# A change to a kernel

A Trainium2 kernel in Tile. Each change is traced through the code before it is run; then its result is given, and at the end why.

## The kernel

This version passes the check below.

~~~python
import itertools
import math
from contextlib import ExitStack
import concourse.bass as bass
import concourse.tile as tile
from concourse import mybir
from concourse._compat import with_exitstack
F32 = mybir.dt.float32
BF16 = mybir.dt.bfloat16
I32 = mybir.dt.int32
U8 = mybir.dt.uint8
U16 = mybir.dt.uint16
F8 = mybir.dt.float8e4
AF = mybir.ActivationFunctionType
ALU = mybir.AluOpType
AX = mybir.AxisListType
PSUM = bass.MemoryType.PSUM
P = 128
LN2_HI, LN2_LO = 0.693359375, -2.12194440e-4
TWO_PI_1 = 6434.0 / 2.0**10
TWO_PI_2 = 2.0 * math.pi - TWO_PI_1
FP8_MAX = 448.0
EXP_POLY = (1.0, 0.5, 0.16666533052921295, 0.04166724160313606, 0.008367542177438736, 0.0013863727217540145)
def exp_exact(nc, pool, out, x, shape):
    k = pool.tile(shape, I32, name="ex_k")
    nc.vector.tensor_scalar(k, x, 1.0 / math.log(2.0), None, ALU.mult)
    r = pool.tile(shape, F32, name="ex_r")
    nc.vector.scalar_tensor_tensor(r, k, -LN2_HI, x, ALU.mult, ALU.add)
    nc.vector.scalar_tensor_tensor(r, k, -LN2_LO, r, ALU.mult, ALU.add)
    p = pool.tile(shape, F32, name="ex_p")
    nc.vector.tensor_scalar(p, r, EXP_POLY[-1], None, ALU.mult)
    for c in EXP_POLY[-2::-1]:
        nc.vector.scalar_tensor_tensor(p, p, c, r, ALU.add, ALU.mult)
    b = pool.tile(shape, F32, name="ex_b")
    nc.vector.tensor_scalar(b, k, 127.0, 0.0, ALU.add, ALU.max)
    bits = pool.tile(shape, I32, name="ex_bits")
    nc.vector.tensor_scalar(bits, b, 255.0, 2.0**23, ALU.min, ALU.mult)
    nc.vector.scalar_tensor_tensor(out, p, 1.0, bits.bitcast(F32), ALU.add, ALU.mult)
def less_turns(nc, out, k, x):
    yield nc.vector.tensor_scalar(k, x, 0.5 / math.pi, None, ALU.mult)
    for o, c in ((x, TWO_PI_1), (out, TWO_PI_2)):
        yield nc.vector.scalar_tensor_tensor(o, k, -c, x, ALU.mult, ALU.add)
@with_exitstack
def ssm_fp8_ffn(
    ctx: ExitStack,
    tc: tile.TileContext,
    xT: bass.AP,
    lens: bass.AP,
    ssm: bass.AP,
    gateT: bass.AP,
    upT: bass.AP,
    downT: bass.AP,
    scales: bass.AP,
    outT: bass.AP,
):
    nc = tc.nc
    L, H, B = xT.shape
    N = ssm.shape[0] // 2
    I = gateT.shape[1]
    LC = L // P
    IC = (I + P - 1) // P
    IP = IC * P
    NA, NB = 16, 32
    HG = 4
    T = HG * B
    G = H // HG
    assert 2 * N == P and B == P and NA * NB == L and H % HG == 0
    const = ctx.enter_context(tc.tile_pool(name="const", bufs=1))
    xp = ctx.enter_context(tc.tile_pool(name="xp", bufs=3))
    dram = ctx.enter_context(tc.tile_pool(name="dram", bufs=1, space=bass.MemoryType.DRAM))
    sm = const.tile([P, 6, H], F32, name="sm")
    nc.sync.dma_start(sm, ssm)
    AT = [0, 2, 1, 3]
    def add_chunks(xg):
        xs = xp.tile([P, T], F32, name="xs", bufs=1)
        nc.vector.tensor_add(xs, xg[:, AT[0], :], xg[:, AT[1], :])
        return xs
    def load_x(g):
        xg = xp.tile([P, LC, T], F32, name="xg")
        nc.sync.dma_start(
            xg.rearrange("p c (h b) -> p c h b", b=B),
            xT[:, g * HG : (g + 1) * HG, :].rearrange("(c p) h b -> p c h b", p=P),
        )
        return xg
    sc = const.tile([P, 6], F32, name="sc")
    nc.sync.dma_start(sc, scales.to_broadcast([P, 6]))
    len_i = const.tile([P, B], I32, name="len_i")
    nc.sync.dma_start(len_i, lens.to_broadcast([P, B]))
    x0 = load_x(0)
    gw = const.tile([P, LC, IP], F32, name="gw")
    uw = const.tile([P, LC, IP], F32, name="uw")
    dw = const.tile([P, IC, L], F32, name="dw")
    FI = I // P
    def load_gate_up(w, src, i0, i1, queue=nc.sync):
        return queue.dma_start(w[:, :, i0:i1], src[:, i0:i1].rearrange("(c p) i -> p c i", p=P))
    def load_down():
        done = nc.scalar.dma_start(dw[:, 0:FI, :], downT[0 : FI * P, :].rearrange("(c p) l -> p c l", p=P))
        if IP > I:
            done = nc.scalar.dma_start(dw[0 : I - FI * P, FI, :], downT[FI * P :, :])
        return done
    IH = 6 * P
    load_gate_up(gw, gateT, 0, IH)
    ps = ctx.enter_context(tc.tile_pool(name="ps", bufs=2, space=PSUM))
    kg = ctx.enter_context(tc.tile_pool(name="kg", bufs=1))
    HB = 512 // NB
    batches = [(0, HG), (HG, HB), (HB, H)]
    NC = NA + 1
    NK = NC + NB
    RB, RZ = 2 * P // NB, P // NB
    NR = 2 * RB + NA
    KP = (NR + RZ) * NB
    kpads = [dram.tile([h1 - h0, KP], F32, name=f"kpad{n}") for n, (h0, h1) in enumerate(batches)]
    kts = [kg.tile([NR + RZ, h1 - h0, NB], F32, name=f"kt{n}") for n, (h0, h1) in enumerate(batches)]
    spare = kg.tile([P, 1], F32, name="spare")
    warm = kg.tile([P, 1], F32, name="warm")
    nc.gpsimd.memset(warm, 0.0)
    still = kg.tile([P, 512], BF16, name="still")
    nc.gpsimd.memset(still, 0.0)
    idx_i = kg.tile([P, NK], I32, name="idx_i")
    nc.gpsimd.iota(idx_i[:, 0:NA], pattern=[[-NB, NA]], base=NB * (NA - 1), channel_multiplier=0)
    nc.gpsimd.iota(idx_i[:, NC:], pattern=[[-1, NB]], base=NB - 1, channel_multiplier=0)
    idx = kg.tile([P, NK], F32, name="idx")
    nc.gpsimd.tensor_copy(idx[:, 0:NA], idx_i[:, 0:NA])
    nc.gpsimd.tensor_copy(idx[:, NC:], idx_i[:, NC:])
    nc.gpsimd.memset(idx[:, NA:NC], 0.5)
    sign = kg.tile([P, 1], F32, name="sign")
    nc.gpsimd.memset(sign[0:N], 1.0)
    nc.gpsimd.memset(sign[N:P], -1.0)
    half_pi = kg.tile([P, 1], F32, name="half_pi")
    nc.gpsimd.memset(half_pi, math.pi / 2)
    upper = kg.tile([P, 1], F32, name="upper")
    nc.gpsimd.memset(upper[0:N], math.pi / 2)
    nc.gpsimd.memset(upper[N:P], 0.0)
    last = kg.tile([1, NR], F32, name="last")
    nc.gpsimd.memset(last, 0.0)
    nc.gpsimd.memset(last[:, NR - 1 :], 1.0)
    gas = [kg.tile([P, w, NR], F32, name=f"ga{n}") for n, w in enumerate((HG, HB))]
    nc.gpsimd.memset(kts[0], 0.0)
    def table(func, ready):
        return nc.scalar.activation(spare, ready, func)
    def after(done):
        return tc.issue_after(done.ins)
    exp_there = table(AF.Exp, warm)
    SH = [P, H]
    def small(name, shape=SH):
        return kg.tile(shape, F32, name=name)
    aim, ca, cb = sm[:, 2, :], sm[:, 3, :], sm[:, 4, :]
    den, a2, U, V = small("den"), small("a2"), small("U"), small("V")
    sa, ta, tb = small("sa"), small("ta"), small("tb")
    signs_there = nc.scalar.activation(sa, ca, AF.Copy, scale=sign)
    with after(signs_there):
        square_there = nc.scalar.activation(a2, aim, AF.Square)
    nc.gpsimd.tensor_mul(U, cb, aim)
    parts_there = nc.gpsimd.tensor_mul(V, sa, aim)
    ex = small("ex", [P, 2, H])
    exp_exact(nc, kg, ex, sm[:, 0:2, :], [P, 2, H])
    dt, are = ex[:, 0, :], ex[:, 1, :]
    wim, wre = small("wim"), small("wre")
    wre_there = nc.vector.scalar_tensor_tensor(wre, are, -1.0, dt, ALU.mult, ALU.mult)
    with after(wre_there):
        nc.vector.tensor_mul(wim, aim, dt)
    def keep_busy(n, there=None):
        nothing = ps.tile([P, 512], F32, name="nothing", tag="gp")
        if there is not None:
            nc.tensor.matmul(nothing[0:NA, 0:NB], idx[:, 0:NA], there, start=True, stop=True)
        for _ in range(n):
            nc.tensor.matmul(nothing, still[:, 0:P], still, start=True, stop=True)
    keep_busy(14)
    keep_busy(12, wim)
    class Powers:
        def __init__(self, n):
            self.n, (self.h0, self.h1) = n, batches[n]
            self.hs = slice(self.h0, self.h1)
            self.H = self.h1 - self.h0
        def tile(self, name, w, shared=True, dtype=F32):
            m = "" if self.n and shared else str(self.n)
            hs = HB if self.n else self.H
            return kg.tile([P, hs, w], dtype, name=name + m, tag=name + m)[:, 0 : self.H, :]
        def angles(self):
            S = [P, self.H, NK]
            ph = self.tile("ph", NK)
            made = nc.vector.tensor_mul(ph, wim[:, self.hs].unsqueeze(2).to_broadcast(S), idx.unsqueeze(1).to_broadcast(S))
            self.ang = self.tile("ang", NC + NK)
            self.cos, self.sin, self.zb = (
                self.ang[:, :, c0:c1] for c0, c1 in ((0, NC), (NC, 2 * NC), (2 * NC, NC + NK))
            )
            yield made
            for done in less_turns(nc, self.ang[:, :, NC:], self.tile("turns", NK, dtype=I32), ph):
                yield done
            for o, r in ((self.cos, self.sin), (self.zb[0:N], self.zb[0:N])):
                yield nc.vector.scalar_tensor_tensor(o, r, -1.0, r, ALU.mult, ALU.min)
        def magnitudes(self):
            self.mag = self.tile("mag", NK, False)
            for h in range(self.h0, self.h1):
                done = nc.scalar.activation(
                    self.mag[:, h - self.h0, :], idx, AF.Exp, scale=wre[:, h : h + 1]
                )
            with after(done):
                return table(AF.Silu, self.mag[:, 0, 0:1])
        def sines(self, between=lambda: None):
            nc.scalar.activation(self.sin, self.sin, AF.Sin)
            done = nc.scalar.activation(self.cos, self.cos, AF.Sin, bias=half_pi)
            with after(done):
                done = between() or done
            with after(done):
                return nc.scalar.activation(self.zb, self.zb, AF.Sin, bias=upper)
        def coefficients(self):
            sin, cos = self.sin[:, :, NA], self.cos[:, :, NA]
            u, v = U[:, self.hs], V[:, self.hs]
            cm1, sw, e, ere, eim, t1, t2, self.al, self.be = (
                self.tile(name, 1)[:, :, 0] for name in ("cm1", "sw", "e1", "ere", "eim", "t1", "t2", "al", "be")
            )
            yield nc.vector.scalar_tensor_tensor(e, self.mag[:, :, NK - 2], 1.0, th[:, self.hs], ALU.add, ALU.mult)
            yield nc.vector.scalar_tensor_tensor(cm1, sin, -2.0, sin, ALU.mult, ALU.mult)
            yield nc.vector.scalar_tensor_tensor(sw, sin, 2.0, cos, ALU.mult, ALU.mult)
            yield nc.vector.scalar_tensor_tensor(ere, cm1, 1.0, e, ALU.add, ALU.mult)
            yield nc.vector.scalar_tensor_tensor(eim, e, 1.0, sw, ALU.add, ALU.mult)
            yield nc.vector.tensor_add(ere, ere, cm1)
            yield nc.vector.tensor_mul(t1, v, eim)
            yield nc.vector.tensor_mul(t2, u, eim)
            yield nc.vector.tensor_mul(self.al, u, ere)
            yield nc.vector.tensor_mul(self.be, v, ere)
            yield nc.vector.tensor_add(self.al, self.al, t1)
            yield nc.vector.tensor_sub(self.be, self.be, t2)
        def products(self):
            S2, S = [P, self.H, 2, NC], [P, self.H, NA]
            za = self.ang[:, :, 0 : 2 * NC].rearrange("p h (s a) -> p h s a", s=2)
            yield nc.vector.tensor_mul(za, za, self.mag[:, :, 0:NC].unsqueeze(2).to_broadcast(S2))
            yield nc.vector.tensor_mul(self.zb, self.zb, self.mag[:, :, NC:])
            cos, sin = self.cos[:, :, 0:NA], self.sin[:, :, 0:NA]
            yield nc.vector.tensor_mul(cos, cos, self.al.unsqueeze(2).to_broadcast(S))
            yield nc.vector.tensor_mul(sin, sin, self.be.unsqueeze(2).to_broadcast(S))
            ga = self.ga = gas[min(self.n, 1)][:, 0 : self.H, :]
            k0 = 2 * RB
            yield nc.vector.tensor_add(ga[:, :, k0:], sin, cos)
            def pair(c0, step):
                a = ga[:, :, c0 : c0 + RB]
                return bass.AP(a.tensor, a.offset, [*a.ap[:-1], [step, 2], a.ap[-1]])
            yield nc.vector.tensor_sub(pair(0, RB), pair(k0, RB), pair(k0 + RZ, 0))
        def response(self, behind=None):
            kp = ps.tile([NR, self.H, NB], F32, name="kp", tag="dp")
            for j in range(self.H):
                nc.tensor.matmul(kp[:, j, :], self.ga[:, j, :], self.zb[:, j, :], start=j == 0, stop=False)
            done = nc.tensor.matmul(kp[:, :, NB - 1], last, sm[0:1, 5, self.hs], start=False, stop=True)
            kt = kts[self.n]
            with after(behind) if behind else ExitStack():
                copied = nc.vector.tensor_copy(kt[0:NR], kp)
            nc.sync.dma_start(kpads[self.n].rearrange("h (a b) -> a h b", b=NB), kt)
            return done, copied
    first = Powers(0)
    *_, turned = first.angles()
    th = small("th")
    with after(exp_there), after(square_there):
        silu_there = first.magnitudes()
    with after(silu_there):
        first_sines = first.sines(lambda: nc.scalar.activation(th, wre, AF.Tanh, scale=0.5))
    keep_busy(8, first.sin[:, :, 0:8])
    with after(parts_there):
        nc.gpsimd.tensor_mul(den, are, are)
        nc.gpsimd.tensor_add(den, den, a2)
        nc.gpsimd.tensor_mul(ta, sa, are)
        nc.gpsimd.tensor_mul(tb, cb, are)
        nc.gpsimd.tensor_sub(U, U, ta)
        coeffs_there = nc.gpsimd.tensor_add(V, V, tb)
    with after(turned):
        nc.vector.reciprocal(den, den)
        nc.vector.scalar_tensor_tensor(U, U, 2.0, den, ALU.mult, ALU.mult)
        nc.vector.scalar_tensor_tensor(V, V, 2.0, den, ALU.mult, ALU.mult)
    *_, first_done = *first.coefficients(), *first.products()
    done, copied = first.response()
    with after(done):
        keep_busy(22)
    inv = const.tile([P, 3], F32, name="inv")
    nsc = const.tile([P, 3], F32, name="nsc")
    psc = const.tile([P, 2], F32, name="psc")
    same = const.tile([P, 1], F32, name="same")
    with after(first_done):
        nc.vector.reciprocal(inv, sc[:, 3:6])
        nc.vector.scalar_tensor_tensor(nsc, sc[:, 0:3], -1.0, sc[:, 3:6], ALU.mult, ALU.mult)
        nc.vector.tensor_mul(nsc[:, 1:2], nsc[:, 1:2], inv[:, 2:3])
        nc.vector.tensor_scalar(psc, nsc[:, 0:2], -1.0, None, ALU.mult)
        nc.vector.tensor_tensor(same, sc[:, 3:4], sc[:, 4:5], ALU.is_equal)
    ngate, nup, ndown = nsc[:, 0:1], nsc[:, 1:2], nsc[:, 2:3]
    pgate, pup = psc[:, 0:1], psc[:, 1:2]
    len_f = const.tile([P, B], F32, name="len_f")
    with after(coeffs_there):
        nc.gpsimd.tensor_copy(len_f, len_i)
        row_i = const.tile([P, LC], I32, name="row_i")
        nc.gpsimd.iota(row_i, pattern=[[P, LC]], base=P - 1, channel_multiplier=-1)
        row_f = const.tile([P, LC], F32, name="row_f")
        nc.gpsimd.tensor_copy(row_f, row_i)
    def build_mask(m, value):
        for c in range(LC):
            done = nc.gpsimd.tensor_scalar(m[:, AT[c], :], len_f, row_f[:, c : c + 1], value, ALU.is_gt, ALU.mult)
        return done
    mask = const.tile([P, LC, B], U8, name="mask")
    all_bits = const.tile([P, 1], F32, name="all_bits")
    with after(first_done):
        nc.vector.memset(all_bits, 255.0)
    with after(copied):
        xs0 = add_chunks(x0)
    with after(build_mask(mask, all_bits)):
        for kt in kts[1:]:
            nc.gpsimd.memset(kt, 0.0)
        if IP > I:
            nc.gpsimd.memset(gw[:, :, I:], 0.0)
            nc.gpsimd.memset(uw[:, :, I:], 0.0)
            nc.gpsimd.memset(dw[I - FI * P :, FI, :], 0.0)
    shared = [const.tile([P, 2, B], F32, name=f"shared{n}") for n in range(HG)]
    with after(coeffs_there):
        for t in shared:
            nc.gpsimd.memset(t[:, 0, :], 0.0)
    chk = ctx.enter_context(tc.tile_pool(name="chk", bufs=1))
    def toeplitz(pool, h):
        st = pool.tile([P, 5, P], F32, name="st")
        n = next(n for n, (_, h1) in enumerate(batches) if h < h1)
        kpad, at = kpads[n], kpads[n].offset + (h - batches[n][0]) * KP
        done = nc.sync.dma_start(st[:, 2:5, :], bass.AP(kpad.tensor, at + 5 * P, [[1, P], [1, 3 * P]]))
        done = nc.sync.dma_start(st[:, 0:2, :], bass.AP(kpad.tensor, at, [[1, P], [2 * P, 2], [1, P]]))
        return st, done
    def convolve(st, xg, xs, j, scale, before=None):
        b = slice(j * B, (j + 1) * B)
        k3, k2, K2, K1, K0 = (st[:, n, :] for n in range(5))
        sp = ps.tile([P, B], F32, name="sp", tag="gp")
        nc.tensor.matmul(sp, K2, xs[:, b], start=True, stop=True)
        t = shared[j]
        with after(before) if before else ExitStack():
            nc.scalar.activation(t[:, 1, :], sp, AF.Copy, scale=scale)
        cp = ps.tile([P, LC, B], F32, name="cp")
        nc.tensor.matmul(cp, K0, xg[:, :, b], start=True, stop=False)
        nc.tensor.matmul(cp[:, 2:4, :], K1, xg[:, 0:2, b], start=False, stop=False)
        nc.tensor.matmul(cp[:, 1, :], k2, xg[:, 2, b], start=False, stop=False)
        done = nc.tensor.matmul(cp[:, 3, :], k3, xg[:, 0, b], start=False, stop=True)
        return cp, t, done
    def pairs(y):
        return y.rearrange("p (k c) b -> p k c b", k=2)
    def twice(t):
        return t.unsqueeze(1).to_broadcast([P, 2, 2, B])
    BATCH = 2
    firsts = [0, *range(1, IC - 2, BATCH), IC - 2, IC - 1, IC]
    NB_Q = len(firsts) - 1
    fin = chk.tile([P, G], F32, name="fin")
    big = chk.tile([P, G * NB_Q], F32, name="big")
    low = chk.tile([P, 2 * LC + IC], F32, name="low")
    with after(coeffs_there):
        nc.gpsimd.memset(low, 0.0)
    any_bad = chk.tile([1, 1], I32, name="any_bad")
    ones = chk.tile([P, 1], F32, name="ones")
    with after(coeffs_there):
        nc.gpsimd.memset(ones, 1.0)
    def low_halves(pool):
        n = 0
        for w in (gw, uw, dw):
            F = w.shape[2]
            for c in range(w.shape[1]):
                junk = pool.tile([P, LC * T], BF16, name="junk", bufs=1)
                nc.scalar.activation(
                    junk[:, 0:F], w.bitcast(U16)[:, c, 0 : 2 * F : 2], AF.Copy, accum_out=low[:, n : n + 1]
                )
                n += 1
                yield
    def verdict():
        nf, nb, nl = fin.shape[1], big.shape[1], low.shape[1]
        ok = chk.tile([P, nf + nb + nl + 1], F32, name="ok")
        nc.vector.tensor_scalar(ok[:, 0:nf], fin, 3.0e38, None, ALU.is_lt)
        nc.vector.tensor_scalar(ok[:, nf : nf + nb], big, 3.0e38, None, ALU.is_lt)
        nc.vector.tensor_scalar(ok[:, nf + nb : nf + nb + nl], low, 0.0, None, ALU.is_equal)
        nc.vector.tensor_copy(ok[:, nf + nb + nl :], same)
        bad = chk.tile([P, 1], F32, name="bad")
        nc.vector.tensor_reduce(bad, ok, AX.X, ALU.min)
        nc.vector.tensor_scalar(bad, bad, -1.0, 1.0, ALU.mult, ALU.add)
        bp = ps.tile([1, 1], F32, name="bp", tag="cp")
        nc.tensor.matmul(bp, ones, bad, start=True, stop=True)
        nc.vector.tensor_scalar(any_bad, bp, 0.0, None, ALU.is_gt)
    def narrow():
        with ExitStack() as arm:
            stp = arm.enter_context(tc.tile_pool(name="stp", bufs=4))
            yp = arm.enter_context(tc.tile_pool(name="yp", bufs=2))
            hp = arm.enter_context(tc.tile_pool(name="hp", bufs=2))
            vp = arm.enter_context(tc.tile_pool(name="vp", bufs=3))
            op = arm.enter_context(tc.tile_pool(name="op", bufs=6))
            gm, um, dm = (w.bitcast(BF16)[:, :, 1::2] for w in (gw, uw, dw))
            def conv(g, q, j, xg, xs, before):
                st, loaded = toeplitz(stp, g * HG + j)
                cp, t, convolved = convolve(st, xg, xs, j, inv[:, 0:1], before)
                nc.vector.scalar_tensor_tensor(
                    pairs(q[:, :, j * B : (j + 1) * B]),
                    pairs(cp),
                    inv[:, 0:1],
                    twice(t),
                    ALU.mult,
                    ALU.add,
                    saturate=False,
                )
                words = q.bitcast(I32)[:, :, j * B // 4 : (j + 1) * B // 4]
                made = nc.vector.tensor_tensor(words, words, mask.bitcast(I32), ALU.bitwise_and)
                if j == HG - 1:
                    junk = vp.tile([P, LC * T], BF16, name="junk", bufs=1)
                    nc.scalar.activation(
                        junk, q.rearrange("p c t -> p (c t)"), AF.Abs, accum_out=fin[:, g : g + 1]
                    )
                return convolved, made, loaded
            def quantise(out, v, acc):
                m = vp.tile([P, BATCH * T], BF16, name="m")
                F = v.shape[1]
                done = nc.scalar.activation(
                    m[:, 0:F], v, AF.Abs, scale=2.0**20 * (1.0 + 2.0**-6), accum_out=acc
                )
                nc.vector.scalar_tensor_tensor(v, m[:, 0:F], 1.5 * 2.0**14, v, ALU.max, ALU.add)
                nc.vector.scalar_tensor_tensor(out, m[:, 0:F], 1.5 * 2.0**14, v, ALU.max, ALU.subtract)
                return done, nc.vector.tensor_scalar(out, out, FP8_MAX, -FP8_MAX, ALU.min, ALU.max)
            def gate_up(g, q, between=lambda: None):
                hq = hp.tile([P, IC, T], BF16, name="hq")
                sums = []
                held = []
                for b, (i0, i1) in enumerate(zip(firsts, firsts[1:])):
                    v = vp.tile([P, BATCH * T], F32, name="v")
                    for i in range(i0, i1):
                        gp = ps.tile([P, T], F32, name="gp")
                        up = ps.tile([P, T], F32, name="up")
                        for o, w in ((gp, gm), (up, um)):
                            for c in range(LC):
                                multiplied = nc.tensor.matmul(
                                    o,
                                    w[:, c, i * P : (i + 1) * P],
                                    q[:, AT[c], :],
                                    start=(c == 0),
                                    stop=(c == LC - 1),
                                )
                        s = vp.tile([P, T], F32, name="s")
                        nc.scalar.activation(s, gp, AF.Silu, scale=pgate)
                        product = nc.vector.scalar_tensor_tensor(
                            v[:, (i - i0) * T : (i - i0 + 1) * T], up, pup, s, ALU.mult, ALU.mult
                        )
                    n = g * NB_Q + b
                    held.append((
                        hq[:, i0:i1, :].rearrange("p c t -> p (c t)"),
                        v[:, 0 : (i1 - i0) * T],
                        big[:, n : n + 1],
                    ))
                    if b == NB_Q - 2:
                        continue
                    with after(product):
                        for args in held:
                            summed, quantised = quantise(*args)
                            sums.append(summed)
                    held = []
                    if b == 2:
                        with after(quantised):
                            between()
                return hq, multiplied, sums, quantised
            LATE = IC - 2
            class Down:
                def __init__(self, g, hq, xg, units, tags, between=iter(()), some=0):
                    self.g, self.hq, self.xg, self.units, self.tags = g, hq, xg, units, tags
                    self.between, self.some = between, some
                    self.dps = [None] * len(units)
                def multiply(self, n, i0, i1):
                    c, t0, t1 = self.units[n]
                    if not i0:
                        self.dps[n] = ps.tile([P, T], F32, name="dp", tag=self.tags[n])[:, 0 : t1 - t0]
                    for i in range(i0, i1):
                        done = nc.tensor.matmul(
                            self.dps[n],
                            dm[:, i, c * P : (c + 1) * P],
                            self.hq[:, i, t0:t1],
                            start=(i == 0),
                            stop=(i == IC - 1),
                        )
                    return done
                def put_out(self, n):
                    c, t0, t1 = self.units[n]
                    o = op.tile([P, T], F32, name="o")[:, 0 : t1 - t0]
                    added = nc.vector.scalar_tensor_tensor(
                        o, self.dps[n], ndown, self.xg[:, AT[c], t0:t1], ALU.mult, ALU.add
                    )
                    with after(added):
                        list(itertools.islice(self.between, self.some))
                    nc.sync.dma_start(
                        outT[c * P : (c + 1) * P, self.g * HG + t0 // B : self.g * HG + t1 // B, :],
                        o.rearrange("p (h b) -> p h b", b=B),
                    )
                    return added
            others = [Powers(n) for n in range(1, len(batches))]
            with after(copied):
                list(others[0].angles())
            with after(first_sines):
                silu_there = others[0].magnitudes()
            with after(silu_there):
                sines_there = others[0].sines(lambda: load_gate_up(uw, upT, 0, IH, nc.scalar))
            with after(sines_there):
                load_gate_up(gw, gateT, IH, I, nc.scalar)
                load_gate_up(uw, upT, IH, I, nc.scalar)
                sines_there = load_down()
            list(others[0].coefficients())
            xg, xs = x0, xs0
            q = yp.tile([P, LC, T], F8, name="q")
            for j in range(HG):
                convolved, made, loaded = conv(0, q, j, xg, xs, sines_there)
                if j == 0:
                    with after(made):
                        list(others[0].products())
            with after(convolved):
                others[0].response(made)
            with after(loaded):
                x_next = load_x(1)
            lows = low_halves(vp)
            whole = [(c, 0, T) for c in range(LC)]
            halves = [*whole[:-1], (LC - 1, 0, T // 2), (LC - 1, T // 2, T)]
            for g in range(G):
                sum_next = []
                hq, multiplied, sums, quantised = gate_up(
                    g, q, (lambda: sum_next.append(add_chunks(x_next))) if g == 0 else lambda: None
                )
                if g == 2:
                    others[1].response()
                if g == G - 1:
                    break
                some = {0: (others[1].angles(), 2), 1: (itertools.chain(others[1].coefficients(), others[1].products()), 5)}
                tags = ["dp", "dp", "dp", "cp" if g == G - 2 else "dp"]
                d = Down(g, hq, xg, whole, tags, *some.get(g, ()))
                xg = x_next
                xs = sum_next.pop() if sum_next else xs
                q = yp.tile([P, LC, T], F8, name="q")
                def head(j, before):
                    return conv(g + 1, q, j, xg, xs, before)
                with after(multiplied):
                    head(0, sums[-2])
                    done, made, _ = head(1, sums[-1])
                with after(sums[-1]):
                    if g == 0:
                        silu_there = others[1].magnitudes()
                    else:
                        list(itertools.islice(lows, 4))
                with after(done):
                    d.multiply(0, 0, LATE)
                    done = d.multiply(1, 0, LATE)
                for n in range(2):
                    with after(done):
                        done, made, loaded = head(2 + n, sums[-1])
                    with after(done):
                        done = d.multiply(n, LATE, IC)
                    with after(made):
                        added = d.put_out(n)
                if g + 2 < G:
                    with after(loaded):
                        x_next = load_x(g + 2)
                SOME = IC // 2
                with after(done):
                    done = d.multiply(2, 0, SOME)
                if g == G - 2:
                    continue
                with after(done):
                    done = d.multiply(2, SOME, IC)
                with after(added):
                    added = d.put_out(2)
                with after(done):
                    d.multiply(3, 0, IC)
                with after(added):
                    added = d.put_out(3)
                if g == 0:
                    with after(silu_there):
                        others[1].sines()
                if g + 2 < G:
                    with after(added):
                        xs = add_chunks(x_next)
            with after(multiplied):
                d.multiply(2, SOME, IC)
                done = d.multiply(3, 0, IC)
            with after(quantised):
                d.put_out(2)
                d.put_out(3)
                verdict()
            d = Down(g, hq, xg, halves, ["dp", "gp", "up", "gp", "up"])
            with after(done):
                d.multiply(0, 0, LATE)
                done = d.multiply(1, 0, LATE)
            for n in range(len(halves)):
                with after(done):
                    done = d.multiply(n, LATE if n < 2 else 0, IC)
                d.put_out(n)
    def wide():
        with ExitStack() as arm:
            wp = arm.enter_context(tc.tile_pool(name="wp", bufs=1))
            wp2 = arm.enter_context(tc.tile_pool(name="wp2", bufs=2))
            masks = [wp.tile([P, LC, B], F32, name=f"mask{n}") for n in range(2)]
            for n, m in enumerate(masks):
                build_mask(m, inv[:, n : n + 1])
            def quantise(out, v, F):
                nc.vector.tensor_scalar(v, v, FP8_MAX, -FP8_MAX, ALU.min, ALU.max)
                m = wp2.tile([P, 4 * T], F32, name="wm")
                nc.scalar.activation(m[:, 0:F], v, AF.Copy, scale=2.0**20)
                mi = m.bitcast(I32)[:, 0:F]
                nc.vector.tensor_scalar(mi, mi, 0x7F800000, 0x00400000, ALU.bitwise_and, ALU.bitwise_or)
                nc.vector.scalar_tensor_tensor(v, m[:, 0:F], 1.5 * 2.0**14, v, ALU.max, ALU.add)
                nc.vector.scalar_tensor_tensor(out, m[:, 0:F], 1.5 * 2.0**14, v, ALU.max, ALU.subtract)
            for g in range(G):
                xg = load_x(g)
                xs = add_chunks(xg)
                qs = [wp.tile([P, LC, T], F32, name=f"wq{n}") for n in range(2)]
                for j in range(HG):
                    cp, t, _ = convolve(toeplitz(wp2, g * HG + j)[0], xg, xs, j, 1.0)
                    y, y1 = (q[:, :, j * B : (j + 1) * B] for q in qs)
                    nc.vector.tensor_add(pairs(y), pairs(cp), twice(t))
                    nc.vector.tensor_mul(y1, y, masks[1])
                    nc.vector.tensor_mul(y, y, masks[0])
                for q in qs:
                    y = q.rearrange("p c t -> p (c t)")
                    quantise(y, y, LC * T)
                hq = wp.tile([P, IC, T], F32, name="whq")
                for i in range(IC):
                    gp = ps.tile([P, T], F32, name="gp")
                    up = ps.tile([P, T], F32, name="up")
                    for o, w, q in ((gp, gw, qs[0]), (up, uw, qs[1])):
                        for c in range(LC):
                            nc.tensor.matmul(
                                o,
                                w[:, c, i * P : (i + 1) * P],
                                q[:, AT[c], :],
                                start=(c == 0),
                                stop=(c == LC - 1),
                            )
                    s = wp2.tile([P, T], F32, name="ws")
                    v = wp2.tile([P, T], F32, name="wv")
                    nc.scalar.activation(s, gp, AF.Silu, scale=ngate)
                    nc.vector.scalar_tensor_tensor(v, up, nup, s, ALU.mult, ALU.mult)
                    quantise(hq[:, i, :], v, T)
                for c in range(LC):
                    o = wp2.tile([P, T], F32, name="wo")
                    dp = ps.tile([P, T], F32, name="dp")
                    for i in range(IC):
                        nc.tensor.matmul(
                            dp,
                            dw[:, i, c * P : (c + 1) * P],
                            hq[:, i, :],
                            start=(i == 0),
                            stop=(i == IC - 1),
                        )
                    nc.vector.scalar_tensor_tensor(o, dp, ndown, xg[:, AT[c], :], ALU.mult, ALU.add)
                    nc.sync.dma_start(
                        outT[c * P : (c + 1) * P, g * HG : (g + 1) * HG, :],
                        o.rearrange("p (h b) -> p h b", b=B),
                    )
    narrow()
    bad = nc.values_load(any_bad[0:1, 0:1], min_val=0, max_val=1)
    with tc.If(bad > 0):
        wide()
def kernel(**inputs):
    import numpy as np
    import concourse.bacc as bacc
    from concourse.bass_utils import run_bass_kernel_spmd
    a = {k: np.asarray(v) for k, v in inputs.items()}
    C = a["L0_cond_C"]
    s = [a[f"L0_ffn_{n}"] for n in (
        "gate_w_scale", "up_w_scale", "down_w_scale", "gate_in_scale", "up_in_scale", "down_in_scale"
    )]
    def reversed_rows(w):
        return w.reshape(-1, P, w.shape[1])[:, ::-1].reshape(w.shape)
    def chunks_for_pairs(x):
        return x.reshape(2, 2, P, *x.shape[1:]).swapaxes(0, 1).reshape(x.shape)
    def ssm_planes(c0, c1):
        lar = a["L0_cond_log_A_real"]
        dt, D = (np.broadcast_to(a[f"L0_cond_{n}"][:, None], lar.shape) for n in ("log_dt", "D"))
        planes = [dt, lar, a["L0_cond_A_imag"], C[..., c0], C[..., c1], D]
        return np.stack(planes).transpose(2, 0, 1)
    arrays = {
        "xT": chunks_for_pairs(a["x"].transpose(2, 1, 0)),
        "lens": a["itok_B_78_3631"].reshape(1, -1),
        "ssm": np.concatenate([ssm_planes(0, 1), ssm_planes(1, 0)]),
        "gateT": reversed_rows(a["L0_ffn_gate_w"].T),
        "upT": reversed_rows(a["L0_ffn_up_w"].T),
        "downT": a["L0_ffn_down_w"].T,
        "scales": np.stack([v.reshape(()) for v in s]).reshape(1, 6),
    }
    arrays = {k: np.ascontiguousarray(v) for k, v in arrays.items()}
    nc = bacc.Bacc("TRN2", target_bir_lowering=False, num_devices=1)
    args = [
        nc.dram_tensor(k, v.shape, mybir.dt.from_np(v.dtype), kind="ExternalInput").ap()
        for k, v in arrays.items()
    ]
    args.append(nc.dram_tensor("outT", arrays["xT"].shape, F32, kind="ExternalOutput").ap())
    with tile.TileContext(nc) as tc:
        ssm_fp8_ffn(tc, *args)
    r = run_bass_kernel_spmd(nc, [arrays], core_ids=[0])
    return np.ascontiguousarray(r.results[0]["outT"].transpose(2, 1, 0))
~~~

## The check

Each version is built for the chip and then run in the instruction-level simulator with its race detector on. The run must end, and the outputs must be finite and agree with the reference within bounds. A version can fail by a data race, a semaphore race, a deadlock, NaN or inf, wrong values, a read of memory that it has not written, or a refusal by the build. The simulator fills memory that was never written with NaN and refuses most reads of bytes that still belong to an earlier tile. Tile gives a tile its slot at its first write; tiles of one tag take their slots in the order in which the code first writes them, while other ready work may be reordered; a deadlock over slots is found when the kernel is built. The race detector takes semaphore waits and drains, with what follows from them, as order. Queue order serves between TensorE's matmuls and transposes, except in the row-tile case below; on another engine it does not order a compute instruction's write after an earlier compute instruction's read, whatever the distance. It also counts as data races, when nothing orders them, two engines on one PSUM bank and 32-partition quadrant, reads included; two matmuls from different row tiles of one tiling mode into one bank and quadrant; and two Pool instructions in which different Q7 cores both read or both write the same 16 partitions, the cores being counted from each operand's start partition. A wait on an engine's compute instruction covers its earlier compute instructions. Most reads of SBUF or PSUM bytes last written under another tensor's name are refused, padding included.

## Change 1, to the kernel above

~~~diff
--- before.py
+++ after.py
@@ -94,10 +94,9 @@
     def load_gate_up(w, src, i0, i1, queue=nc.sync):
         return queue.dma_start(w[:, :, i0:i1], src[:, i0:i1].rearrange("(c p) i -> p c i", p=P))
     def load_down():
-        done = nc.scalar.dma_start(dw[:, 0:FI, :], downT[0 : FI * P, :].rearrange("(c p) l -> p c l", p=P))
+        nc.sync.dma_start(dw[:, 0:FI, :], downT[0 : FI * P, :].rearrange("(c p) l -> p c l", p=P))
         if IP > I:
-            done = nc.scalar.dma_start(dw[0 : I - FI * P, FI, :], downT[FI * P :, :])
-        return done
+            nc.sync.dma_start(dw[0 : I - FI * P, FI, :], downT[FI * P :, :])
     IH = 6 * P
     load_gate_up(gw, gateT, 0, IH)
     ps = ctx.enter_context(tc.tile_pool(name="ps", bufs=2, space=PSUM))
@@ -490,8 +489,7 @@
                 sines_there = others[0].sines(lambda: load_gate_up(uw, upT, 0, IH, nc.scalar))
             with after(sines_there):
                 load_gate_up(gw, gateT, IH, I, nc.scalar)
-                load_gate_up(uw, upT, IH, I, nc.scalar)
-                sines_there = load_down()
+                sines_there = load_gate_up(uw, upT, IH, I, nc.scalar)
             list(others[0].coefficients())
             xg, xs = x0, xs0
             q = yp.tile([P, LC, T], F8, name="q")
@@ -526,7 +524,10 @@
                     return conv(g + 1, q, j, xg, xs, before)
                 with after(multiplied):
                     head(0, sums[-2])
-                    done, made, _ = head(1, sums[-1])
+                    done, made, loaded = head(1, sums[-1])
+                if g == 0:
+                    with after(loaded):
+                        load_down()
                 with after(sums[-1]):
                     if g == 0:
                         silu_there = others[1].magnitudes()
~~~

### Trace

1. The hunks in order.
 - Hunk 1: `load_down` issues its `dw` DMAs on `nc.sync` instead of `nc.scalar` and no longer returns an instruction. It touches `dw[:, 0:FI, :]` and, when `IP > I`, `dw[0 : I - FI * P, FI, :]`.
 - Hunk 2: the early call to `load_down` goes, and `sines_there` now names the DMA that fills `uw[:, :, IH:I]`.
 - Hunk 3: `head(1, ...)` now binds `loaded`. For `g == 0`, `load_down()` runs inside `after(loaded)`, before the `after(sums[-1])` block. No pool tag, PSUM bank or shape changes.

2. Operands of hunk 1. The access patterns are the old ones: DRAM rows viewed as `p c l` into SBUF partitions, F32 to F32. It is neither a cast, a transpose nor an accumulate. The Trainium skill states that a DMA issued from SP or from ACT is HWDGE alike, and that plain copies belong there, so the new queue is legal. Each partition receives FI runs of L floats. With L = NA * NB = 512 that is 2 KiB per run; 8 partitions per engine give 8*FI runs, far below 65,535 descriptors.

3. Return value. Does any caller still use the result of `load_down`? The only remaining call is `load_down()` as a bare statement in the `g == 0` block. The old use, `sines_there = load_down()`, is replaced by `sines_there = load_gate_up(uw, upT, IH, I, nc.scalar)`, and `load_gate_up` has `return queue.dma_start(...)`. So `sines_there.ins` exists when `conv(0, q, j, xg, xs, sines_there)` enters `after(before)`.

4. Effect of the new anchor on ACT. In `convolve` the instruction under `after(before)` is `nc.scalar.activation(t[:, 1, :], sp, AF.Copy, scale=scale)`. The anchor is an ACT-queue DMA in both versions, one or two DMAs earlier now. The edge only shapes queue order. The data order of that activation comes from `sp` (its matmul writes it), `t` and the scale `inv[:, 0:1]`, all tracked through tile accesses. The two removed ACT DMAs read DRAM input and write `dw` alone; nothing else used their position, apart from the anchor now renamed.

5. Who reads `dw`, and is any read written in the code before the new load? The readers are these.
 - `Down.multiply`, through `dm[:, i, c * P : (c + 1) * P]`.
 - `low_halves`, through `w.bitcast(U16)`.
 - `wide()`, through `dw[:, i, ...]`.
 
 For g = 0 the sequence in code is `gate_up(0, ...)` (reads `gm`, `um` only), construction of `Down` (no instruction), `head(0)`, `head(1)`, `load_down()`, the `sums[-1]` block, then `d.multiply(0, 0, LATE)`. Thus the first `multiply` follows the load.

6. `low_halves` more closely. `lows = low_halves(vp)` is a generator, so nothing is issued at creation. It is advanced by `list(itertools.islice(lows, 4))` only in the `else` of `if g == 0`, so first at g = 1. Items 0..7 are `gw` and `uw` (LC = 4 each), and `dw` starts at item 8, reached at g = 3. All come after the load. The `wide` body follows `narrow()` altogether.

7. Does the first matmul on `dw` really wait? The load and `multiply` access the same tile `dw`, the latter through a bitcast view of step 2 over its bytes. The read-after-write is tracked from the tile's access history, so a PE wait on the DMA's completion is generated. For the last chunk, `i = IC - 1` reads partitions of `dw[:, FI, :]` written by two sources when `IP > I`: the memset `dw[I - FI * P :, FI, :]` and the second DMA. They cover disjoint partitions, together all 128. The memset is written before either, under the same tile name. No byte of chunk FI is left unwritten.

8. Is `load_down` run exactly once? The `if g == 0:` block is reached once, provided the loop does not break at g = 0; `if g == G - 1: break` requires G = 1. `g == 2` and the two-stage prefetch `load_x(1)` show that more groups exist. The size H is not printed, but `batches` with `(HG, HB), (HB, H)` where HB = 16 needs H above 16, hence G above 4.

9. Does `loaded` exist, and on which engine? `conv` returns `convolved, made, loaded`, where `loaded` is `done` from `toeplitz`, the second `nc.sync.dma_start` into `st[:, 0:2, :]`. The moved DMAs are also on sync, so the edge applies to them: they queue behind the Toeplitz load of h = 5. Later `done, made, loaded = head(2 + n, sums[-1])` rebinds the name before `after(loaded)` around `load_x(g + 2)`, so that user sees the same instruction as before.

10. Could the sync queue and PE wait on each other? Slots of `st` are 4. The opening convs j = 0..3 take all four; `head(0)` and `head(1)` take the fifth and sixth, waiting for the matmuls of conv j = 0 and j = 1 of group 0. Those matmuls need group 0's Toeplitz loads, `x0` and PSUM, none of them `dw`. The load of h = 5 also needs `kpads[1]`, written by `others[0].response(made)`, whose chain uses ACT sines, DVE products and PE. It needs nothing from `dw`.

11. After `load_down`, PE needs `dw` for `d.multiply(0, 0, LATE)`. The sync queue's next Toeplitz loads (h = 6, 7) need slots freed by group 0's convs 2 and 3, done earlier. The output stores of `put_out` need `dp`, which needs `dw`; these lie after `load_down` in code. If the scheduler places `load_x(2)` or a Toeplitz load ahead, those wait on earlier users of their slots, the Toeplitz load also on `kpads[1]`: `xg` has 3 slots, and `load_x(2)` takes the third, free. Every edge points from earlier code to later, so no cycle forms.

12. The ACT queue at g = 0: `sums[-2]`, `sums[-1]` and `others[1].magnitudes()` have no dependence on `dw`. The second pending `quantise` completes inside `gate_up`. The `dp` tag holds 2 slots, for n = 0 and n = 1; `put_out(n)` frees them, with the order unchanged.

13. SBUF overwrites: could the later write hit bytes in use? `dw` is in `const` with `bufs=1`, a single tile of its own name, and no earlier reader exists, so there is no write-after-read. DRAM `downT` is read only. Two HWDGE DMAs finishing out of order touch disjoint regions; the Trainium skill warns that completion is not FIFO, but the wait concerned is on each DMA's own completion.

14. Weighing: the riskiest new access is PE's first `dm` read in `d.multiply(0, 0, LATE)` against the late DMA. It is closed by `load_down()` preceding it in code with a tracked dependency on `dw`. The likely effect is only timing. The forecast is a pass.

Verdict before the run: it passes the check (chance of passing: 95 in 100).

### Result

The version passed the check. It also gave the right result on a Trainium2 chip.

## Why change 1 passed

A near version read memory that it had not written, or went out of bounds:

~~~text
RuntimeError: Attempt to read data for sbuf tensor dw_73 (id: 12) accessed memory that's uninitialized
~~~

From that version to this one:

~~~diff
--- before.py
+++ after.py
@@ -525,5 +525,8 @@
                 with after(multiplied):
                     head(0, sums[-2])
-                    done, made, _ = head(1, sums[-1])
+                    done, made, loaded = head(1, sums[-1])
+                if g == 0:
+                    with after(loaded):
+                        load_down()
                 with after(sums[-1]):
                     if g == 0:
@@ -541,8 +544,6 @@
                     with after(made):
                         added = d.put_out(n)
-                with after(loaded):
-                    if g == 0:
-                        load_down()
-                    if g + 2 < G:
+                if g + 2 < G:
+                    with after(loaded):
                         x_next = load_x(g + 2)
                 SOME = IC // 2
~~~

The easiest place to break was the first read of `dw`: `d.multiply(0, 0, LATE)` at `g == 0`, which reads `dm[:, i, c * P : (c + 1) * P]`, a bitcast of `dw`. The early load is gone, so apart from the memset of a padded tail only `load_down()` writes `dw`.

What keeps it right is `with after(loaded): load_down()`, placed after `head(1, sums[-1])` and before the multiply block. The matmul then finds an earlier writer of the same tile, and a wait on the DMA is generated. Since `low_halves` is a generator first advanced at `g == 1`, it reaches `dw` later still, and `wide()` follows `narrow()`.

The near version called `load_down()` only after the `for n in range(2)` loop. By then `d.multiply(0, 0, LATE)`, `d.multiply(1, 0, LATE)` and both `d.multiply(n, LATE, IC)` had been written with no load before them. Its message names tensor `dw_73` as uninitialized; it does not name the reader, likely the first of those matmuls.

The deciding rule comes from the order of the code, confirmed by the message: dependencies follow the order in which accesses are written, so a read written ahead of the load cannot wait for it. This version's right result on the chip was run; the near version on a chip was not run.

The trace in hindsight. Steps 5 and 7 decided it: they place `load_down()` before `d.multiply(0, 0, LATE)` and join the pair through accesses to the one tile `dw`. Recounted: `gw` and `uw` give 4 + 4 items, so `dw` is item 8 of `lows`, reached at `g == 3` after 4 items each at `g == 1` and `g == 2`; `st` has 4 slots, so h = 4 and h = 5 are its fifth and sixth tiles. Step 8 had to infer `G` above 4 because `H` is not printed. The result settles the open doubts of steps 10 to 12 about a cycle: the build found none and the run ended.

To carry over. When a load is postponed past code that used to follow it, list every reader of the tile, bitcast views and generators included, and check that the load is still written before the first one; an `issue_after` edge placed later cannot supply a dependency the reader never recorded.
